# A change to a kernel

A Trainium2 kernel in raw Bass. Each change is traced through the code before it is run; then its result is given, and at the end why.

## The inputs

From the reference program:

~~~python
kernel_name = 'mk_sandwich_d1_jaxref_r4_a225a8'
_drawn_inputs = setup_inputs
def setup_inputs(seed: int=0):
    np.random.seed(seed)
    _w = jnp.asarray
    def _L0_attn_setup():
        import jax, jax.numpy as jnp
        import numpy as np
        import math
        B, N, D, H = (8, 1024, 256, 16)
        DH = D // H
        key = jax.random.key(seed)
        k1, k2, k3, k4 = jax.random.split(key, 4)
        s = 1.0 / math.sqrt(D)
        return {'x': jax.random.normal(k1, (B, N, D), dtype=jnp.float32), 'Wqk': jax.random.normal(k2, (D, D), dtype=jnp.float32) * s, 'Wv': jax.random.normal(k3, (D, D), dtype=jnp.float32) * s, 'Wo': jax.random.normal(k4, (D, D), dtype=jnp.float32) * s, 'tau': jnp.ones((H, 1, 1), dtype=jnp.float32)}
    _L0_attn_in = _L0_attn_setup()
    def _L0_ffn_setup():
        import jax, jax.numpy as jnp
        import numpy as np
        import math
        D_MODEL = 256
        D_FF = 1024
        NUM_EXPERTS = 8
        NUM_SHARED = 1
        E_ROUTED = NUM_EXPERTS - NUM_SHARED
        TOP_K = 2
        CAP_FACTOR = 1.25
        B, S = (4, 512)
        T = B * S
        CAPACITY = math.ceil(CAP_FACTOR * T * TOP_K / E_ROUTED)
        SHARED_SCALE = 1.0
        def _layernorm(x, g, b, eps=1e-05):
            mu = jnp.mean(x, axis=-1, keepdims=True)
            var = jnp.mean((x - mu) ** 2, axis=-1, keepdims=True)
            return (x - mu) * jax.lax.rsqrt(var + eps) * g + b
        key = jax.random.key(seed)
        ks = jax.random.split(key, 10)
        s = 0.02
        return {'x': jax.random.normal(ks[0], (B, S, D_MODEL), dtype=jnp.float32), 'ln_g': jnp.ones((D_MODEL,), jnp.float32), 'ln_b': jnp.zeros((D_MODEL,), jnp.float32), 'Wr': jax.random.normal(ks[1], (D_MODEL, E_ROUTED), jnp.float32) * s, 'W1': jax.random.normal(ks[2], (E_ROUTED, D_MODEL, D_FF), jnp.float32) * s, 'W3': jax.random.normal(ks[3], (E_ROUTED, D_MODEL, D_FF), jnp.float32) * s, 'W2': jax.random.normal(ks[4], (E_ROUTED, D_FF, D_MODEL), jnp.float32) * s, 'W1s': jax.random.normal(ks[5], (D_MODEL, D_FF), jnp.float32) * s, 'W3s': jax.random.normal(ks[6], (D_MODEL, D_FF), jnp.float32) * s, 'W2s': jax.random.normal(ks[7], (D_FF, D_MODEL), jnp.float32) * s}
    _L0_ffn_in = _L0_ffn_setup()
    _d = {'L0_attn_x': _L0_attn_in['x'], 'L0_attn_Wqk': _L0_attn_in['Wqk'], 'L0_attn_Wv': _L0_attn_in['Wv'], 'L0_attn_Wo': _L0_attn_in['Wo'], 'L0_attn_tau': _L0_attn_in['tau'], 'L0_ffn_ln_g': _L0_ffn_in['ln_g'], 'L0_ffn_ln_b': _L0_ffn_in['ln_b'], 'L0_ffn_Wr': _L0_ffn_in['Wr'], 'L0_ffn_W1': _L0_ffn_in['W1'], 'L0_ffn_W3': _L0_ffn_in['W3'], 'L0_ffn_W2': _L0_ffn_in['W2'], 'L0_ffn_W1s': _L0_ffn_in['W1s'], 'L0_ffn_W3s': _L0_ffn_in['W3s'], 'L0_ffn_W2s': _L0_ffn_in['W2s']}
    _x0 = _d['L0_attn_x']
    _d['L0_attn_x'] = jax.random.normal(jax.random.fold_in(jax.random.key(seed), 1), (4, 2048, 256), dtype=_x0.dtype)
    del _x0
    return _d
def setup_inputs(seed=0):
    import zlib
    import numpy as np
    out = dict(_drawn_inputs(seed))
    spreads = {'L0_attn_tau': (1.0, 0.2), 'L0_ffn_ln_g': (1.0, 0.2), 'L0_ffn_ln_b': (0.0, 0.1)}
    factors = {}
    for name, (base, spread) in spreads.items():
        noise = np.random.default_rng([zlib.crc32(name.encode()), seed]).standard_normal(out[name].shape)
        drawn = base * np.exp(spread * noise) if base else spread * noise
        out[name] = jnp.asarray(drawn.astype(out[name].dtype))
    for name, factor in factors.items():
        out[name] = (out[name] * factor).astype(out[name].dtype)
    return out
~~~

## The kernel

This version passes the check below. Parts that the changes do not touch are left out, as marked.

~~~python
from contextlib import ExitStack
import numpy as np
import concourse.bass as bass
from concourse import mybir
ALU = mybir.AluOpType
ACT = mybir.ActivationFunctionType
AX = mybir.AxisListType
F32 = mybir.dt.float32
F32R = mybir.dt.float32r
BF16 = mybir.dt.bfloat16
I32 = mybir.dt.int32
U32 = mybir.dt.uint32
P = 128
EPS = 1e-5
BIG = 3.0e38
OPEN = 4
TOP_K = 2
NOMINAL_TOKENS = 4 * 512
class Chain:
    def __init__(self, eng, sem, base):
        self.eng, self.sem, self.base, self.n = eng, sem, base, 0
    def step(self, ins):
        self.n += 1
        ins.then_inc(self.sem, 1)
    def settle(self):
        self.eng.wait_ge(self.sem, self.base + self.n)
    def link(self, ins):
        self.step(ins)
        self.settle()
def sandwich_kernel(nc, x_in, Wqk, Wv, Wo, tau, ln_g, ln_b, Wr, W1, W3, W2, W1s, W3s, W2s, out):
# ... lines 31 to 37 left out
    FM = F // P
    E = Wr.shape[1]
    CAP = -(-int(NOMINAL_TOKENS * TOP_K * 5) // (4 * E))
    GT = 4
# ... lines 42 to 44 left out
    GB = N // GW
    TB = N // P
    ST = -(-CAP // P)
# ... lines 48 to 54 left out
    ROOM = ST * P
# ... lines 56 to 58 left out
    assert LASTW < P and 2 * E * ROOM + 2 * GT * P <= SENT_ROWS
# ... lines 60 to 74 left out
    with ExitStack() as ctx:
        def sb(name, shape, dt=F32):
            return ctx.enter_context(nc.sbuf_tensor("sb_" + name, shape, dt))
        def sem(name):
            return ctx.enter_context(nc.semaphore(name))
        bank = [ctx.enter_context(nc.psum_tensor(f"bank{i}", [P, 512], F32)) for i in range(8)]
# ... lines 81 to 84 left out
        earlier = sb("earlier", [P, P], BF16)
# ... lines 86 to 88 left out
        rank = sb("rank", [P, E])
# ... lines 90 to 134 left out
        last_y = [xin[:, 0, :, :], xin[:, 1, :, :], xn[:, :, :], hr[:, :, :].rearrange("p k (t d) -> p (k t) d", d=D)]
        st = sb("st", [P, GT, 6])
        mv = sb("mv", [P, GT, 2])
        rstd = sb("rstd", [P, GT])
        nbias = sb("nbias", [P, GT])
        t_scale = [sb(f"t_scale{k}", [P, GT])[:, :] for k in range(2)]
        stB = sb("stB", [P, GT, 6])
        mvB = sb("mvB", [P, GT, 2])
        rstdB = sb("rstdB", [P, GT])
        nbiasB = sb("nbiasB", [P, GT])
        veB = sb("veB", [P, GT])
        st2 = sb("st2", [P, GT, 6])
        mv2 = sb("mv2", [P, GT, 2])
        ve2 = sb("ve2", [P, GT])
        rstd2 = sb("rstd2", [P, GT])
        veA = sb("veA", [P, GT])
        gs = flat4(ln_o[:, :, :]).rearrange("p (k j) -> p k j", k=KC)
        gf, tsb = by_tile(own[:, 0:KC * D]), by_tile(own[:, KC * D:2 * KC * D])
        sS = hr[:, 0, 0:KC * P].rearrange("p (k j) -> p k j", k=KC)
        sD = hr[:, 0, KC * P:2 * KC * P].rearrange("p (k j) -> p k j", k=KC)
        lc = sb("lc", [P, KC, DH])
        small = sb("small", [P, 8, KC])
        m_hi = sb("m_hi", [P, KC, D], F32R)
        m_lo = sb("m_lo", [P, KC, D], F32R)
        blank = act[:, :, :].rearrange("p s n -> p (s n)")[:, 0:SPARE * UW]
        lg = sb("lg", [P, GT, E])
# ... lines 161 to 167 stand in the diff
        pos = sb("pos", [P, GT, 2])
        sendto = sb("sendto", [P, GB, GT, 2], U32)
        shift = sb("shift", [P, E])
        second = sb("second", [P, E, ST])
        moved = sb("moved", [P, E, ST])
        gidx = sb("gidx", [P, E * ST], U32)
        gcur = sb("gcur", [P, 2, HALF], U32)
        scur = sb("scur", [P, 2, 2, HALF], U32)
        exd = sb("exd", [P, 2, 2, HALF])
        gsum = sb("gsum", [P, HALF])
        grec = sb("grec", [P, HALF])
        gdif = sb("gdif", [P, HALF])
        gate = sb("gate", [P, 2, 2, HALF])
        LGW = GT * 8
        counts = bank[6][:, LGW:LGW + GT * 2 * E]
        totals = bank[6][:, LGW + GT * 2 * E:LGW + (GT + 1) * 2 * E]
        pool_go = sem("pool_go")
        dve_go = sem("dve_go")
        sp_go = sem("sp_go")
        const_in = sem("const_in")
        const_ok = sem("const_ok")
        tau_ok = sem("tau_ok")
        wvT_ps = sem("wvT_ps")
        wvT_ok = sem("wvT_ok")
        x_in_s = [sem(f"x_in{i}") for i in range(2)]
# ... lines 193 to 223 left out
        lg_ok = sem("lg_ok")
        r_chain = sem("r_chain")
        r_oh = sem("r_oh")
        r_cnt = sem("r_cnt")
        r_slot = sem("r_slot")
        s_chain = sem("s_chain")
# ... lines 230 to 305 left out
            for h in range(HELD):
                body(seq[h], seq[h + 1], seq[h + 2], lambda place: between(2 * FM * h + place))
        def stored(s):
            return sum((n + HELD) % 2 == s for n in range(FIRST))
        NCH = NG + 2 * E
        def piece(j, wset, stage):
            if j < 4:
                return wup_hi[wset][:, j // 2, j % 2, :], wup_lo[wset][:, j // 2, j % 2, :], stage[j % 3]
            m0 = (j - 4) * (FM // 2)
            return (wdn_hi[wset][:, m0:m0 + FM // 2, :], wdn_lo[wset][:, m0:m0 + FM // 2, :],
                    stage[j % 3].rearrange("p (m d) -> p m d", d=D))
        LAST0 = 8
        IN_HELD = min((2 * FM * HELD - LAST0) // 2, NG - 1)
        LAST_AT = [LAST0 + g * (2 * FM * HELD - LAST0) // IN_HELD for g in range(IN_HELD)]
        PLACES = 2 * FM * GB
        LEAD = 8
        TIMES = 2 * PLACES - LEAD
        timetable = [[] for _ in range(TIMES)]
        for q in range(GB):
            for name, at in (("x_stats", 1), ("x_norm", 3), ("x_turn0", 4), ("x_low0", 5), ("x_turn1", 6),
                             ("x_gram", 7)):
                timetable[4 * q + at].append((name, q))
        for name, at in (("m_gram", 20), ("m_turn", 22), ("m_sym", 23), ("m_times_wqk", 24), ("m_keep_t", 25),
                         ("m_dots", 26), ("m_keep_s", 27), ("m_diag", 28), ("m_rowdiag", 30), ("m_logits", 31),
                         ("m_exp", 32), ("m_softmax", 33), ("m_times_wo", 34), ("m_keep_n", 35),
                         ("m_times_wv", 36), ("m_high", 36), ("m_low", 37)):
# ... lines 332 to 341 stand in the diff
            return 2 if isinstance(b, int) and b == 0 and q % 2 else 4
        def x_bank(b, k):
            return 6 + k if isinstance(b, int) and b == 0 else 7
        def beside(steps, place, b):
            attend(steps, PLACES - LEAD + place, b - 1)
            if place >= LEAD:
                attend(steps, place - LEAD, b)
        def beside_last(steps, route, place):
            attend(steps, PLACES - LEAD + place, B - 1)
            route(place)
        shared_at = {9: 0, 13: 1, 17: 2, 20: 3, 24: 4, 28: 5}
        WEIGHTS_AT = (1, 3, 5, 7, 9, 11)
        LOW_BEHIND = 2
        def attend(steps, place, b):
# ... lines 356 to 362 stand in the diff
            eng.wait_ge(t_act, g + 1)
            x, y = flat4(last_x[g % TX][:, tiles, :]), flat4(last_y[g % TY][:, tiles, :])
            v.tensor_tensor(x, x, y, ALU.add).then_inc(done, 1)
        DVE_TILES, POOL_TILES = slice(0, 1), slice(1, GT)
        block = ctx.enter_context(nc.Block())
        @block.sync
        def _(sp):
            for opened in (xtlo_ok, hT_ok, g_done, o_ok, m_act, lno_ok, x2_ok, *x2_out, u_ok, ut_ps, lg_ps,
                           lg_ok, r_slot, xhi_ok, xlo_ok, xt_ps, xn_ok, b_ps, ht_ps, h_out, act_ok, silu_ok, alo_ok, dn_done,
                           y_sb, *y_out):
                sp.sem_inc(opened, OPEN)
            def load_piece(w, j, up, dn, stage):
                if not (isinstance(w, int) and w == 0 and j < 3):
                    sp.wait_ge(w_lo, w * PIECES + (j - 2))
                    sp.sem_inc(sp_go, 1)
                if j < 4:
                    src = up[j // 2][(j % 2) * P:(j % 2 + 1) * P, :]
                    dst = stage[j % 3]
                else:
                    half = FM // 2
                    src = dn.rearrange("(m p) d -> p m d", p=P)[:, (j - 4) * half:(j - 3) * half, :]
                    dst = stage[j % 3].rearrange("p (m d) -> p m d", d=D)
                sp.dma_start(dst, src).then_inc(stage_in[j % 3], 16)
            def load_x(b, q):
                sp.dma_start(xin[:, q % 2, :, :], x_t[b * GB + q]).then_inc(x_in_s[q % 2], 16)
            def first_x(b, q):
# ... lines 389 to 419 left out
            steps = {"x_norm": next_x, "m_dots": first_res, "u_stats": store_x2, "u_turn0": next_res,
                     "u_turn1": store_h}
# ... lines 422 to 438 left out
            with nc.allow_non_contiguous_dma(reason="vectors of 256 values"):
                for dst, src in ((gcol, ln_g), (bcol, ln_b)):
                    sp.dma_start(dst[:, :], src.rearrange("(k p) -> p k", p=P)).then_inc(const_in, 16)
                for h in range(HB):
                    src = tau.rearrange("(k h) a b -> (a b) h k", h=HB)[:, h, :]
                    sp.dma_start(taus[h * DH:(h + 1) * DH, :], src.broadcast_to([DH, KC])).then_inc(const_in, 16)
            sp.wait_ge(const_ok, NCONST)
            for place in range(PLACES - LEAD):
# ... lines 447 to 450 left out
                if place in CLEAR_AT:
                    k = CLEAR_AT.index(place)
                    sp.dma_start(sent_t[:, k * CLEAR:(k + 1) * CLEAR, :],
                                 blank.rearrange("p (a w) -> p a w", a=1).broadcast_to([P, CLEAR, SPARE * UW])
# ... lines 455 to 460 left out
            with sp.Fori(1, B) as b:
                first_x(b, 0)
                for place in range(PLACES):
                    j, step = place // (2 * FM), place % (2 * FM)
                    if step == 2 and j < GB - 1:
                        load_h(b - 1, j + 1)
                    if step == 6 and j > 0:
                        store_y(b - 1, j - 1)
                    beside(steps, place, b)
                    if (j, step) == (GB - 1, 10):
# ... lines 471 to 526 left out
        def _(pool):
            v = nc.gpsimd
            n_const = [0]
            def made(ins, settle=False):
                n_const[0] += 1
                ins.then_inc(const_ok, 1)
                if settle:
# ... lines 534 to 539 left out
            made(v.memset(ebase[:, :], float(np.e)))
            made(v.memset(carry[:, :, :], 0.0))
            made(v.iota(base[:, :, :], [[E * ROOM, 2], [ROOM, E]], base=0, channel_multiplier=0,
                        allow_small_or_imprecise_dtypes=True))
            made(v.iota(lostid[:, :], [[P, GT * 2]], base=2 * E * ROOM, channel_multiplier=1,
# ... lines 545 to 548 left out
            made(v.iota(rank[:, :], [[-1, E]], base=E, channel_multiplier=0, allow_small_or_imprecise_dtypes=True))
# ... lines 550 to 553 left out
            made(v.affine_select(out=ident[:, :], in_=ones[:, :], compare_op=ALU.is_equal, fill=0.0, base=0,
                                 pattern=[[-1, P]], channel_multiplier=1))
            made(v.affine_select(out=earlier[:, :], in_=onesb[:, :], compare_op=ALU.is_ge, fill=0.0, base=-1,
# ... lines 557 to 576 left out
            def o_add(b, q):
                pool.wait_ge(lno_ok, OPEN + b * GB + (q + 1))
                pool.wait_ge(xres_in[q % 2], b * (16 * (GB // 2)) + 16 * (q // 2 + 1))
                v.tensor_tensor(x2[:, q % 2, :, :], ln_o[:, :, :], x2[:, q % 2, :, :], ALU.add).then_inc(x2_ok, 1)
# ... lines 581 to 583 left out
            def u_send(t):
                def step(b, q):
                    if t == 0:
                        pool.wait_ge(r_slot, OPEN + b * GB + (q + 1))
                        if isinstance(b, int) and b == 0 and q == 0:
                            pool.wait_ge(none_in, 16 * len(CLEAR_AT))
                        elif q > 0:
                            pool.wait_ge(sent[q - 1], b * SENT + SENT)
                        else:
                            pool.wait_ge(sent[GB - 1], b * SENT)
                        pool.sem_inc(pool_go, 1)
                    for c in range(2):
                        pool.indirect_dma_start(sent_d, bass.IndirectOffsetOnAxis(ap=sendto[:, q, t, c:c + 1], axis=0),
                                                u[q][:, t, :], None).then_inc(sent[q], 16)
                return step
            steps = {"x_stats": x_rstd, "x_low0": x_part, "o_stats": o_rstd, "o_add": o_add, "u_stats": u_rstd,
# ... lines 600 to 639 left out
            def scatter(e, part, par):
# ... lines 641 to 649 left out
                for t in range(HALF):
                    w = LASTW if part * HALF + t == ST - 1 else P
                    pool.indirect_dma_start(y_d, bass.IndirectOffsetOnAxis(ap=scur[0:w, par, part, t:t + 1], axis=0),
                                            ysb[0:w, part, t, :], None, compute_op=ALU.add
# ... lines 654 to 691 left out
        def _(act_e):
# ... lines 693 to 697 left out
            def x_keep(k):
                def step(b, q):
                    act_e.wait_ge(xt_ps, OPEN + b * (2 * GB) + (2 * q + k + 1))
                    if q == 0 and k == 0:
                        act_e.wait_ge(o_ok, OPEN + b * GB)
                    s.activation(xT_hi[:, k, q * GW:(q + 1) * GW], bank[x_bank(b, k)][:, :],
                                 ACT.Copy).then_inc(xthi_ok, 1)
                return step
            def m_step(dst, src, ready, count, func=ACT.Copy):
                def step(b, q):
                    act_e.wait_ge(ready, b * (MP if ready is m_pe else MD) + count)
                    s.activation(dst, src, func).then_inc(m_act, 1)
                return step
            def m_gram(b, q):
                act_e.wait_ge(g_done, OPEN + b * GB + GB)
                act_e.wait_ge(x2_ok, OPEN + b * GB)
                for k in range(KC):
                    ins = s.activation(gs[:, k, :], bank[4 + k][:, :], ACT.Copy)
                ins.then_inc(m_act, 1)
            def keep_s(b, q):
                act_e.wait_ge(lg_ps, OPEN + b * GB)
                act_e.wait_ge(h_out, OPEN + b * (16 * GB))
                m_step(hr[:, 0, 0:KC * P], bank[6][:, 0:KC * P], m_pe, 3)(b, q)
            def o_norm(b, q):
                act_e.wait_ge(b_nb, b * GB + (q + 1))
                act_e.wait_ge(x2_ok, OPEN + b * GB + q)
                for t in range(GT):
                    ins = s.activation(ln_o[:, t, :], bank[o_bank(b, q) + t // 2][:, (t % 2) * D:(t % 2 + 1) * D],
                                       ACT.Identity, scale=rstdB[:, t:t + 1], bias=nbiasB[:, t:t + 1])
                ins.then_inc(lno_ok, 1)
            def u_keep(k):
                def step(b, q):
                    act_e.wait_ge(ut_ps, OPEN + b * (2 * GB) + (2 * q + k + 1))
                    act_e.wait_ge(lg_ps, OPEN + b * GB + q)
                    act_e.wait_ge(h_out, OPEN + b * (16 * GB) + 16 * q)
                    s.activation(hr[:, k, :], bank[7][:, :], ACT.Identity,
                                 scale=gcol[:, k:k + 1], bias=bcol[:, k:k + 1]).then_inc(hT_ok, 1)
                return step
            tflat = flat4(tsb)
            steps = {"x_turn0": x_high, "x_low0": x_keep(0), "x_gram": x_keep(1), "m_gram": m_gram,
                     "m_keep_t": m_step(tflat, bank[4][:, :], m_pe, 2), "m_keep_s": keep_s,
                     "m_exp": m_step(lc[:, :, :], lc[:, :, :], m_dve, 3, ACT.Exp),
                     "m_keep_n": m_step(tflat, bank[6][:, :], m_pe, 5),
                     "m_high": m_step(m_hi[:, :, :].rearrange("p k d -> p (k d)"), bank[4][:, :], m_pe, 6),
                     "o_norm": o_norm, "u_turn0": u_keep(0), "u_turn1": u_keep(1)}
            def prep(c, k):
                if c.expert is not None:
                    act_e.wait_ge(ht_ps, OPEN + c.x * 2 + (k + 1))
                    act_e.wait_ge(hlo_ok, c.n)
                    s.activation(hfull[:, k, 0:c.w], bank[7][:, 0:c.w], ACT.Identity,
# ... lines 748 to 770 left out
            def take_y(c):
                act_e.wait_ge(dn_done, OPEN + c.n * FM + FM)
                if c.expert is None:
# ... lines 774 to 779 left out
                    for h in range(2):
                        ins = s.activation(flat4(ysb[:, c.slot, 2 * h:2 * h + 2, :]), bank[2 + h][:, :], ACT.Copy)
                else:
# ... lines 783 to 786 left out
                    for t, w in enumerate(c.widths):
                        ins = s.activation(ysb[0:w, c.slot, t, :], bank[2 + t // 2][0:w, (t % 2) * D:(t % 2 + 1) * D],
                                           ACT.Copy, scale=gate[0:w, par, c.slot, t:t + 1])
                ins.then_inc(y_sb, 1)
            def body(prev, c, nxt, between=lambda place: None, late=False):
                for m in range(FM):
# ... lines 793 to 796 left out
                    a = bank[4 if c.wide and m % 2 else 0]
# ... lines 798 to 807 left out
            s.activation(wvT[:, :, :].rearrange("p k d -> p (k d)"), bank[6][:, :], ACT.Copy).then_inc(wvT_ok, 1)
# ... lines 809 to 853 left out
            for g in range(sum(at + 2 < 2 * FM * HELD for at in LAST_AT), NG):
                last_norm(g)
        @block.tensor
        def _(pe):
            t_ = nc.tensor
            def three(o, a_hi, a_lo, b_hi, b_lo, start, stop):
                t_.matmul(o, a_lo, b_hi, start=start, stop=False, skip_group_check=True)
                t_.matmul(o, a_hi, b_lo, start=False, stop=False, skip_group_check=True)
                return t_.matmul(o, a_hi, b_hi, start=False, stop=stop, skip_group_check=True)
            def x_turn(k):
                def step(b, q):
                    if k == 0:
                        pe.wait_ge(xn_ok, OPEN + b * GB + (q + 1))
                        pe.wait_ge(xtlo_ok, OPEN + b * (2 * GB) + 2 * q)
                    elif not (isinstance(b, int) and b == 0):
                        pe.wait_ge(xtlo_ok, OPEN + b * (2 * GB) + (2 * q + 1))
                    for t in range(GT):
                        ins = t_.transpose(bank[x_bank(b, k)][:, t * P:(t + 1) * P], xn[:, t, k * P:(k + 1) * P], ident[:, :])
                    ins.then_inc(xt_ps, 1)
                return step
            def x_gram(b, q):
# ... lines 875 to 877 left out
                for t in range(GT):
                    for k in range(KC):
                        ins = t_.matmul(bank[4 + k][:, :], xx[:, t, 0, k * P:(k + 1) * P],
# ... lines 881 to 883 left out
            def m_turn(b, q):
                pe.wait_ge(m_act, OPEN + b * MA + 1)
                pe.wait_ge(xtlo_ok, OPEN + b * (2 * GB) + 2 * GB)
                pe.wait_ge(r_slot, OPEN + b * GB)
                for k in range(KC):
                    for c in range(KC):
                        ins = t_.transpose(bank[6][:, k * D + c * P:k * D + (c + 1) * P],
                                           gs[:, c, D + k * P:D + (k + 1) * P], ident[:, :])
                ins.then_inc(m_pe, 1)
            def m_times_wqk(b, q):
                pe.wait_ge(m_dve, b * MD + 1)
                for c in range(KC):
                    for k in range(KC):
                        ins = t_.matmul(bank[4][:, c * D:(c + 1) * D], gf[:, k, c * P:(c + 1) * P], wqk[:, k, :],
                                        start=(k == 0), stop=(k == KC - 1))
                ins.then_inc(m_pe, 1)
            def m_dots(b, q):
                pe.wait_ge(m_act, OPEN + b * MA + 2)
                for c in range(KC):
                    for k in range(KC):
                        ins = t_.matmul(bank[6][:, c * P:(c + 1) * P], wqk[:, k, c * P:(c + 1) * P],
                                        tsb[:, k, c * P:(c + 1) * P], start=(k == 0), stop=(k == KC - 1))
                ins.then_inc(m_pe, 1)
            def m_rowdiag(b, q):
                pe.wait_ge(m_dve, b * MD + 2)
                t_.matmul(bank[5][:, 0:KC * P], ones[:, :], hr[:, 0, KC * P:2 * KC * P],
                          start=True, stop=True).then_inc(m_pe, 1)
            def m_times_wo(b, q):
                pe.wait_ge(m_dve, b * MD + 4)
                for c in range(KC):
                    ins = t_.matmul(bank[6][:, c * D:(c + 1) * D], sD[:, c, :], wo[:, c, :], start=True, stop=True)
                ins.then_inc(m_pe, 1)
            def m_times_wv(b, q):
                pe.wait_ge(m_act, OPEN + b * MA + 5)
                pe.wait_ge(wvT_ok, 1)
                for c in range(KC):
                    for k in range(KC):
                        ins = t_.matmul(bank[4][:, c * D:(c + 1) * D], wvT[:, k, c * P:(c + 1) * P], tsb[:, k, :],
                                        start=(k == 0), stop=(k == KC - 1))
                ins.then_inc(m_pe, 1)
            def o_mix(b, q):
                if q == 0:
                    pe.wait_ge(m_dve, b * MD + MD)
                if not (isinstance(b, int) and b == 0):
                    pe.wait_ge(lno_ok, OPEN + b * GB + q)
                elif q > 1:
                    pe.wait_ge(lno_ok, OPEN + (q - 1))
                for t in range(GT):
                    o = bank[o_bank(b, q) + t // 2][:, (t % 2) * D:(t % 2 + 1) * D]
                    cols = slice(q * GW + t * P, q * GW + (t + 1) * P)
                    for k in range(KC):
                        ins = three(o, xT_hi[:, k, cols], xT_lo[:, k, cols], m_hi[:, k, :], m_lo[:, k, :],
                                    k == 0, k == KC - 1)
                ins.then_inc(o_ok, 1)
            def u_turn(k):
                def step(b, q):
                    if k == 0:
                        pe.wait_ge(u_ok, OPEN + b * GB + (q + 1))
                        pe.wait_ge(xtlo_ok, OPEN + b * (2 * GB) + 2 * GB)
                    pe.wait_ge(hT_ok, OPEN + b * (2 * GB) + (2 * q + k))
                    for t in range(GT):
                        ins = t_.transpose(bank[7][:, t * P:(t + 1) * P], u[q][:, t, k * P:(k + 1) * P], ident[:, :])
                    ins.then_inc(ut_ps, 1)
# ... lines 947 to 953 stand in the diff
                                        start=(k == 0), stop=(k == KC - 1))
# ... lines 955 to 963 stand in the diff
                                  start=False, stop=False, skip_group_check=True)
                for t in range(GT):
                    ins = t_.matmul(totals, onesb[:, :], of[t], start=False, stop=(t == GT - 1),
                                    skip_group_check=True)
                ins.then_inc(r_cnt, 1)
            steps = {"x_turn0": x_turn(0), "x_turn1": x_turn(1), "x_gram": x_gram, "m_turn": m_turn,
                     "m_times_wqk": m_times_wqk, "m_dots": m_dots, "m_rowdiag": m_rowdiag,
                     "m_times_wo": m_times_wo, "m_times_wv": m_times_wv, "o_mix": o_mix,
                     "u_turn0": u_turn(0), "u_turn1": u_turn(1), "u_route": u_route, "u_count": u_count}
            def turn(c, k):
                if k == 0:
                    pe.wait_ge(gathered[c.slot], c.landed)
                if not (isinstance(c.x, int) and c.x == 0 and k == 0):
                    pe.wait_ge(hf_ok, c.x * 2 + k)
                for t, w in enumerate(c.widths):
                    ins = t_.transpose(bank[7][:, t * P:t * P + w], rows[0:w, c.slot, t, k * P:(k + 1) * P],
                                       ident[0:w, 0:w])
                ins.then_inc(ht_ps, 1)
            def up(c, m, first_wide):
                if m == 0:
                    pe.wait_ge(hlo_ok, c.n + 1)
                    pe.wait_ge(w_lo, c.opening)
                back = 1 if c.wide and not (first_wide and m == 0) else 0
                for which, freed, full in ((0, silu_ok, a_ps), (1, act_ok, b_ps)):
                    o = bank[(4 if c.wide and m % 2 else 0) + which][:, 0:c.w]
# ... lines 989 to 995 left out
            def down(c, m):
# ... lines 997 to 999 left out
                for t, w in enumerate(c.widths):
                    cols = slice(t * P, t * P + w)
                    ins = three(bank[2 + t // 2][0:w, (t % 2) * D:(t % 2 + 1) * D],
# ... lines 1003 to 1020 left out
            for k in range(KC):
                for c in range(KC):
                    ins = t_.transpose(bank[6][:, k * D + c * P:k * D + (c + 1) * P], tsb[:, c, k * P:(k + 1) * P],
# ... lines 1024 to 1049 left out
        def _(dve):
            v = nc.vector
            SQ = float(np.sqrt(np.float32(N)))
            def stats(ch, src, st_, mv_):
                for t in range(GT):
                    ins = v.bn_stats(st_[:, t, :], src(t))
                ch.link(ins)
# ... lines 1057 to 1059 left out
                ch.link(ins)
            def x_stats(b, q):
                dve.wait_ge(x_in_s[q % 2], b * (8 * GB) + 16 * (q // 2 + 1))
                ch = Chain(dve, a_chain, (b * GB + q) * 2)
                stats(ch, lambda t: xin[:, q % 2, t, :], st, mv)
                v.tensor_scalar(veA[:, :], mv[:, :, 1], EPS, None, ALU.add).then_inc(a_var, 1)
            def x_norm(b, q):
# ... lines 1067 to 1071 left out
                for t in range(GT):
                    ins = v.tensor_scalar(xn[:, t, :], xin[:, q % 2, t, :], mv[:, t, 0:1], rstd[:, t:t + 1],
                                          ALU.subtract, ALU.mult)
                ins.then_inc(xn_ok, 1)
            def x_low(k):
                def step(b, q):
                    dve.wait_ge(xthi_ok, b * (2 * GB) + (2 * q + k + 1))
                    v.tensor_tensor(xT_lo[:, k, q * GW:(q + 1) * GW], bank[x_bank(b, k)][:, :],
                                    xT_hi[:, k, q * GW:(q + 1) * GW].bitcast(F32), ALU.subtract).then_inc(xtlo_ok, 1)
                return step
            M_AT = {"turn": 0, "logits": 1, "softmax": 6}
            M_STEPS = 9
            gflat = flat4(gf)
            def m_sum(b, q):
# ... lines 1086 to 1089 left out
                ch = Chain(dve, m_chain, b * M_STEPS + M_AT["turn"])
                ch.step(v.tensor_tensor(gf, gs[:, :, 0:D], gs[:, :, D:2 * D], ALU.add))
            def m_sym(b, q):
                dve.wait_ge(m_chain, b * M_STEPS + 1)
                dve.wait_ge(m_pe, b * MP + 1)
                v.tensor_tensor(gflat, gflat, bank[6][:, :], ALU.add).then_inc(m_dve, 1)
            def m_diag(b, q):
                dve.wait_ge(m_act, OPEN + b * MA + 3)
                v.tensor_tensor(sD, sS, ident[:, :].rearrange("p (a j) -> p a j", a=1).broadcast_to([P, KC, P]),
                                ALU.mult).then_inc(m_dve, 1)
                dve.wait_ge(m_dve, b * MD + 2)
                v.tensor_reduce(small[:, 0, :], sD, AX.X, ALU.add)
            def m_logits(b, q):
                ch = Chain(dve, m_chain, b * M_STEPS + M_AT["logits"])
                dve.wait_ge(m_pe, b * MP + 4)
                ch.link(v.scalar_tensor_tensor(out=hr[:, 0, 0:KC * P], in0=hr[:, 0, 0:KC * P], scalar=2.0,
                                               in1=bank[5][:, 0:KC * P], op0=ALU.mult, op1=ALU.subtract))
                hm = headmask[:, :, :].rearrange("p h e -> p (h e)").rearrange("p (a j) -> p a j", a=1)
                ch.link(v.tensor_tensor(sS, sS, hm.broadcast_to([P, KC, P]), ALU.mult))
                ch.link(v.tensor_reduce(lc[:, :, :], sS.rearrange("p k (h e) -> p k e h", e=DH), AX.X, ALU.add))
                for k in range(KC):
                    ins = v.tensor_scalar(lc[:, k, :], lc[:, k, :], small[:, 0, k:k + 1], taus[:, k:k + 1],
                                          ALU.subtract, ALU.mult)
                ch.link(ins)
                ch.link(v.tensor_reduce(small[:, 1, :], lc[:, :, :], AX.X, ALU.max))
# ... lines 1115 to 1117 left out
            def m_softmax(b, q):
                ch = Chain(dve, m_chain, b * M_STEPS + M_AT["softmax"])
                dve.wait_ge(m_act, OPEN + b * MA + 4)
                ch.link(v.tensor_reduce(small[:, 2, :], lc[:, :, :], AX.X, ALU.add))
                ch.link(v.reciprocal(small[:, 3, :], small[:, 2, :]))
                for k in range(KC):
                    ins = v.tensor_scalar(lc[:, k, :], lc[:, k, :], small[:, 3, k:k + 1], None, ALU.mult)
                ch.link(ins)
                for k in range(KC):
                    own = lc[:, k, :].rearrange("p (a e) -> p a e", a=1).broadcast_to([P, HB, DH])
                    ins = v.tensor_tensor(sD[:, k, :].rearrange("p (h e) -> p h e", e=DH), headmask[:, :, :],
                                          own, ALU.mult)
                ins.then_inc(m_dve, 1)
            def m_low(b, q):
                flat = lambda t: t.rearrange("p k d -> p (k d)")
                dve.wait_ge(m_act, OPEN + b * MA + 6)
                v.tensor_tensor(flat(m_lo[:, :, :]), bank[4][:, :], flat(m_hi[:, :, :]).bitcast(F32),
                                ALU.subtract).then_inc(m_dve, 1)
            def o_stats(b, q):
                ch = Chain(dve, b_chain, (b * GB + q) * 2)
                dve.wait_ge(o_ok, OPEN + b * GB + (q + 1))
                stats(ch, lambda t: bank[o_bank(b, q) + t // 2][:, (t % 2) * D:(t % 2 + 1) * D], stB, mvB)
                v.tensor_scalar(veB[:, :], mvB[:, :, 1], EPS, None, ALU.add).then_inc(b_var, 1)
            def o_norm(b, q):
                dve.wait_ge(b_rstd, b * GB + (q + 1))
                v.scalar_tensor_tensor(out=nbiasB[:, :], in0=mvB[:, :, 0], scalar=-1.0, in1=rstdB[:, :],
                                       op0=ALU.mult, op1=ALU.mult).then_inc(b_nb, 1)
            def u_stats(b, q):
                ch = Chain(dve, u_chain, (b * GB + q) * 2)
                dve.wait_ge(x2_ok, OPEN + b * GB + (q + 1))
                stats(ch, lambda t: x2[:, q % 2, t, :], st2, mv2)
                v.tensor_scalar(ve2[:, :], mv2[:, :, 1], 1.0 + EPS, EPS * EPS, ALU.mult, ALU.add).then_inc(b_var2, 1)
            def u_norm(b, q):
                g = b * GB + q
                dve.wait_ge(b_rstd2, g + 1)
                if not (isinstance(b, int) and b == 0):
                    dve.wait_ge(sent[q], b * SENT)
                    dve.wait_ge(ut_ps, OPEN + g * 2 - 2 * (GB - 1))
                elif q in (1, 2):
                    dve.wait_ge(w_lo, PIECES)
                elif q == 0:
                    dve.wait_ge(m_pe, MP)
                for t in range(GT):
# ... lines 1161 to 1186 stand in the diff
                g = b * GB + q
                ch = Chain(dve, s_chain, g * S_STEPS)
                over_t = carry[:, :, :].rearrange("p (a c) e -> p a c e", a=1).broadcast_to([P, GT, 2, E])
                dve.wait_ge(r_cnt, g + 1)
                ch.link(v.tensor_tensor(place_of[:, :, :, :], counts.rearrange("p (t c e) -> p t c e", c=2, e=E), over_t,
                                        ALU.add))
                ch.step(v.tensor_tensor(carry[:, :, :], carry[:, :, :], totals.rearrange("p (c e) -> p c e", e=E),
                                        ALU.add))
                ch.link(v.scalar_tensor_tensor(out=lost[:, :, :, :], in0=place_of[:, :, :, :], scalar=float(ROOM),
# ... lines 1196 to 1207 stand in the diff
                dve.sem_inc(r_slot, 1)
# ... lines 1209 to 1216 stand in the diff
                v.tensor_tensor(lo, src, hi.bitcast(F32), ALU.subtract).then_inc(w_lo, 1)
            def prep(c):
                if c.expert is not None:
                    par = 1 - c.wset
                    dve.wait_ge(gathered[c.slot], c.landed)
                    if not (isinstance(c.expert, int) and c.expert < 2):
                        dve.wait_ge(added[c.slot], c.expert * (16 * HALF) - 16 * HALF)
                    v.tensor_copy(scur[:, par, c.slot, :], rows[:, c.slot, 0:HALF, TOK]).then_inc(e_dst, 1)
                dve.wait_ge(hhi_ok, c.n + 1)
                if not (isinstance(c.n, int) and c.n == 0):
                    dve.wait_ge(b_ps, OPEN + (c.n - 1) * FM)
                v.tensor_tensor(h_lo[:, c.slot, :, 0:c.w], hfull[:, :, 0:c.w],
                                h_hi[:, c.slot, :, 0:c.w].bitcast(F32), ALU.subtract).then_inc(hlo_ok, 1)
            def low(c, m):
                dve.wait_ge(ahi_ok, c.n * FM + (m + 1))
                dve.wait_ge(dn_done, OPEN + c.n * FM + (m - 3))
                v.tensor_tensor(act_lo[:, m % 4, 0:c.w], act[:, m % 2, 0:c.w],
                                act_hi[:, m % 4, 0:c.w].bitcast(F32), ALU.subtract).then_inc(alo_ok, 1)
            def gates(c):
                par, cols = 1 - c.wset, bass.ds(c.expert * ST + c.slot * HALF, HALF)
                ch = Chain(dve, e_chain, c.x * 3)
                ex = exd[:, par, c.slot, :]
                dve.wait_ge(e_exp, c.x + 1)
                if not (isinstance(c.expert, int) and c.expert < 2):
                    dve.wait_ge(y_sb, OPEN + c.n - 3)
                ch.link(v.tensor_scalar(gsum[:, :], ex, 1.0, None, ALU.add))
                ch.link(v.reciprocal(grec[:, :], gsum[:, :]))
                ch.link(v.scalar_tensor_tensor(out=gdif[:, :], in0=ex, scalar=1.0, in1=second[:, :, :].rearrange("p e s -> p (e s)")[:, cols],
                                               op0=ALU.subtract, op1=ALU.mult))
                v.scalar_tensor_tensor(out=gate[:, par, c.slot, :], in0=gdif[:, :], scalar=1.0, in1=grec[:, :],
                                       op0=ALU.add, op1=ALU.mult).then_inc(e_gate, 1)
            def body(prev, c, nxt, between=lambda place: None, late=False):
                for m in range(FM):
# ... lines 1250 to 1253 left out
                    v.tensor_tensor(act[:, m % 2, 0:c.w], bank[(4 if c.wide and m % 2 else 0) + 1][:, 0:c.w],
                                    act[:, m % 2, 0:c.w], ALU.mult).then_inc(act_ok, 1)
# ... lines 1256 to 1264 left out
            v.tensor_scalar(taus[:, :], taus[:, :], 1.0 / SQ, None, ALU.mult).then_inc(tau_ok, 1)
# ... lines 1266 to 1277 left out
            def indices():
                ch = Chain(dve, i_chain, 0)
                over_s = lambda a: a.rearrange("p (e a) -> p e a", a=1).broadcast_to([P, E, ST])
                flat = lambda a: a.rearrange("p e s -> p (e s)")
                slots = slot[:, :].rearrange("p (a s) -> p a s", a=1).broadcast_to([P, E, ST])
                ch.step(v.tensor_scalar(shift[:, :], carry[:, 0, :], -1.0, float(E * ROOM), ALU.mult, ALU.add))
                ch.link(v.tensor_tensor(second[:, :, :], slots, over_s(carry[:, 0, :]), ALU.is_ge))
                ch.link(v.tensor_tensor(moved[:, :, :], second[:, :, :], over_s(shift[:, :]), ALU.mult))
                ch.step(v.tensor_tensor(gidx[:, :], flat(moved[:, :, :]), row1[:, :], ALU.add))
                ch.settle()
                dve.sem_inc(r_idx, 1)
            def route(place):
# ... lines 1290 to 1294 left out
                if place == INDEX_AT:
# ... lines 1296 to 1307 left out
            def last_stats(g):
                y = last_y[g % TY]
                dve.wait_ge(t_y[g % TY], 16 * (g // TY + 1))
                if g >= FIRST:
                    dve.wait_ge(y_sb, OPEN + NCH - HELD + (g - FIRST) + 1)
                    v.tensor_tensor(flat4(y), flat4(y), flat4(ysb[:, (g - FIRST) % 2, :, :]), ALU.add).then_inc(t_sum, 1)
                    dve.wait_ge(t_sum, g - FIRST + 1)
                stats(Chain(dve, t_chain, 2 * g), lambda t: y[:, t, :], st, mv)
                v.tensor_scalar(veA[:, :], mv[:, :, 1], EPS, None, ALU.add).then_inc(t_var, 1)
            def last_bias(g):
                dve.wait_ge(t_rstd, g + 1)
                v.scalar_tensor_tensor(out=nbias[:, :], in0=mv[:, :, 0], scalar=-1.0, in1=t_scale[g % 2],
                                       op0=ALU.mult, op1=ALU.mult).then_inc(t_nb, 1)
# ... lines 1321 to 1353 left out
~~~

## The check

Each version is built for the chip and then run in the instruction-level simulator with its race detector on. The run must end, and the outputs must be finite and agree with the reference within bounds. A version can fail by a data race, a semaphore race, a deadlock, NaN or inf, wrong values, a read of memory that it has not written, or a refusal by the build. The simulator fills memory that was never written with NaN and refuses most reads of bytes that still belong to an earlier tile.

## Change 1, to the kernel above

~~~diff
--- before.py
+++ after.py
@@ -161,7 +161,7 @@
         same = sb("same", [P, GT, E])
         best = sb("best", [P, 2, GT])
         first = sb("first", [P, GT])
-        oh = sb("oh", [P, GT, 2, E], BF16)
+        oh = sb("oh", [P, 2, GT, 2, E], BF16)
         place_of = sb("place_of", [P, GT, 2, E])
         lost = sb("lost", [P, GT, 2, E])
         carry = sb("carry", [P, 2, E])
@@ -332,10 +332,10 @@
             timetable[at].append((name, 0))
         for q in range(GB):
             for name, at in (("o_mix", 0), ("o_stats", 1), ("o_norm", 3), ("o_add", 4), ("u_stats", 6),
-                             ("u_norm", 9), ("u_turn0", 10), ("u_turn1", 12), ("u_route", 13), ("u_count", 15),
-                             ("u_slot", 15)):
+                             ("u_norm", 9), ("u_turn0", 10), ("u_turn1", 12), ("u_route", 13), ("r_top", 14), ("r_next", 15),
+                             ("u_count", 17), ("u_slot", 18), ("u_place", 19)):
                 timetable[38 + 4 * q + at].append((name, q))
-        for q, at in enumerate((57, 84, 88, 92)):
+        for q, at in enumerate((58, 84, 88, 92)):
             for t in range(GT):
                 timetable[at + t].append((f"u_send{t}", q))
         def o_bank(b, q):
@@ -356,7 +356,7 @@
             for name, q in timetable[place]:
                 if name in steps:
                     steps[name](b, q)
-        INDEX_AT = 9
+        INDEX_AT = 14
         CLEAR_AT = range(15, 15 + 32 // CLEAR)
         def last_add(v, eng, g, tiles, done):
             eng.wait_ge(t_x[g % TX], 16 * (g // TX + 1))
@@ -947,7 +947,7 @@
                 return step
             def u_route(b, q):
                 pe.wait_ge(hT_ok, OPEN + b * (2 * GB) + (2 * q + 2))
-                pe.wait_ge(r_slot, OPEN + b * GB + q)
+                pe.wait_ge(lg_ok, OPEN + b * GB + q)
                 for t in range(GT):
                     for k in range(KC):
                         ins = t_.matmul(bank[6][:, t * 8:t * 8 + E], hr[:, k, t * P:(t + 1) * P], wr[:, k, :],
@@ -955,9 +955,10 @@
                 ins.then_inc(lg_ps, 1)
             def u_count(b, q):
                 pe.wait_ge(r_oh, b * GB + (q + 1))
-                t_.matmul(counts, earlier[:, :], oh[:, :, :, :].rearrange("p t c e -> p (t c e)"),
+                pe.wait_ge(r_slot, OPEN + b * GB + q)
+                t_.matmul(counts, earlier[:, :], oh[:, q % 2, :, :, :].rearrange("p t c e -> p (t c e)"),
                           start=True, stop=False, skip_group_check=True)
-                of = [oh[:, t, :, :].rearrange("p c e -> p (c e)") for t in range(GT)]
+                of = [oh[:, q % 2, t, :, :].rearrange("p c e -> p (c e)") for t in range(GT)]
                 for t in range(1, GT):
                     for s in range(t):
                         t_.matmul(counts[:, t * 2 * E:(t + 1) * 2 * E], onesb[:, :], of[s],
@@ -1161,26 +1162,29 @@
                     v.tensor_scalar(u[q][:, t, 0:D], x2[:, q % 2, t, :], mv2[:, t, 0:1], rstd2[:, t:t + 1],
                                     ALU.subtract, ALU.mult)
                 v.tensor_copy(u[q][:, :, TOK], tokid[:, bass.ds(g * GT, GT)]).then_inc(u_ok, 1)
-            R_STEPS, S_STEPS = 10, 8
-            def u_route(b, q):
+            R_STEPS, S_STEPS = 9, 8
+            def top(b, q, c, ch):
+                over_e = lambda a: a.rearrange("p (t a) -> p t a", a=1).broadcast_to([P, GT, E])
+                of_e = rank[:, :].rearrange("p (a e) -> p a e", a=1).broadcast_to([P, GT, E])
+                logits = bank[6][:, 0:LGW].rearrange("p (t e) -> p t e", e=8)[:, :, 0:E] if c == 0 else lg[:, :, :]
+                ch.link(v.tensor_reduce(best[:, c, :], logits, AX.X, ALU.max))
+                ch.link(v.tensor_tensor(same[:, :, :], logits, over_e(best[:, c, :]), ALU.is_equal))
+                ch.link(v.tensor_tensor(same[:, :, :], same[:, :, :], of_e, ALU.mult))
+                ch.link(v.tensor_reduce(first[:, :], same[:, :, :], AX.X, ALU.max))
+                return logits, v.tensor_tensor(oh[:, q % 2, :, c, :], same[:, :, :], over_e(first[:, :]), ALU.is_equal)
+            def r_top(b, q):
                 g = b * GB + q
                 ch = Chain(dve, r_chain, g * R_STEPS)
-                over_e = lambda a: a.rearrange("p (t a) -> p t a", a=1).broadcast_to([P, GT, E])
-                of_e = rank[:, :].rearrange("p (a e) -> p a e", a=1).broadcast_to([P, GT, E])
                 dve.wait_ge(lg_ps, OPEN + g + 1)
-                v.tensor_copy(lg[:, :, :], bank[6][:, 0:LGW].rearrange("p (t e) -> p t e", e=8)[:, :, 0:E]
-                              ).then_inc(lg_ok, 1)
+                logits, ins = top(b, q, 0, ch)
+                ch.link(ins)
+                v.scalar_tensor_tensor(out=lg[:, :, :], in0=oh[:, q % 2, :, 0, :], scalar=-BIG, in1=logits,
+                                       op0=ALU.mult, op1=ALU.add).then_inc(lg_ok, 1)
+            def r_next(b, q):
+                g = b * GB + q
+                ch = Chain(dve, r_chain, g * R_STEPS + 5)
                 dve.wait_ge(lg_ok, OPEN + g + 1)
-                for c in range(2):
-                    ch.link(v.tensor_reduce(best[:, c, :], lg[:, :, :], AX.X, ALU.max))
-                    ch.link(v.tensor_tensor(same[:, :, :], lg[:, :, :], over_e(best[:, c, :]), ALU.is_equal))
-                    ch.link(v.tensor_tensor(same[:, :, :], same[:, :, :], of_e, ALU.mult))
-                    ch.link(v.tensor_reduce(first[:, :], same[:, :, :], AX.X, ALU.max))
-                    ins = v.tensor_tensor(oh[:, :, c, :], same[:, :, :], over_e(first[:, :]), ALU.is_equal)
-                    if c == 0:
-                        ch.link(ins)
-                        ch.link(v.scalar_tensor_tensor(out=lg[:, :, :], in0=oh[:, :, 0, :], scalar=-BIG,
-                                                       in1=lg[:, :, :], op0=ALU.mult, op1=ALU.add))
+                _, ins = top(b, q, 1, ch)
                 ins.then_inc(r_oh, 1)
                 v.tensor_tensor(u[q][:, :, GAP], best[:, 1, :], best[:, 0, :], ALU.subtract)
             def u_slot(b, q):
@@ -1196,12 +1200,16 @@
                                                in1=lostid[:, :].rearrange("p (t c a) -> p t c a", c=2, a=1
                                                                           ).broadcast_to([P, GT, 2, E]),
                                                op0=ALU.is_ge, op1=ALU.mult))
-                ch.link(v.scalar_tensor_tensor(out=place_of[:, :, :, :], in0=place_of[:, :, :, :], scalar=float(ROOM - 1),
+                ch.step(v.scalar_tensor_tensor(out=place_of[:, :, :, :], in0=place_of[:, :, :, :], scalar=float(ROOM - 1),
                                                in1=base[:, :, :].rearrange("p (a c) e -> p a c e", a=1
                                                                            ).broadcast_to([P, GT, 2, E]),
                                                op0=ALU.min, op1=ALU.add))
+            def u_place(b, q):
+                g = b * GB + q
+                ch = Chain(dve, s_chain, g * S_STEPS + 4)
+                ch.settle()
                 ch.link(v.tensor_tensor(place_of[:, :, :, :], place_of[:, :, :, :], lost[:, :, :, :], ALU.max))
-                ch.link(v.tensor_tensor(place_of[:, :, :, :], place_of[:, :, :, :], oh[:, :, :, :], ALU.mult))
+                ch.link(v.tensor_tensor(place_of[:, :, :, :], place_of[:, :, :, :], oh[:, q % 2, :, :, :], ALU.mult))
                 ch.link(v.tensor_reduce(pos[:, :, :], place_of[:, :, :, :], AX.X, ALU.add))
                 ch.step(v.tensor_copy(sendto[:, q, :, :], pos[:, :, :]))
                 ch.settle()
@@ -1209,8 +1217,8 @@
             steps = {"x_stats": x_stats, "x_norm": x_norm, "x_low0": x_low(0), "x_gram": x_low(1),
                      "m_turn": m_sum, "m_sym": m_sym, "m_diag": m_diag, "m_logits": m_logits,
                      "m_softmax": m_softmax, "m_low": m_low, "o_stats": o_stats, "o_norm": o_norm,
-                     "u_stats": u_stats, "u_norm": u_norm, "u_route": u_route,
-                     "u_slot": u_slot}
+                     "u_stats": u_stats, "u_norm": u_norm, "r_top": r_top, "r_next": r_next,
+                     "u_slot": u_slot, "u_place": u_place}
             def low_piece(w, j, wset, stage):
                 hi, lo, src = piece(j, wset, stage)
                 dve.wait_ge(w_hi, w * PIECES + (j + 1))
~~~

### Trace

1. Hunks in order.
- `oh` gains a leading dimension of 2.
- The timetable adds `r_top` at 14, `r_next` at 15 and `u_place` at 19, and moves `u_count` to 17 and `u_slot` to 18. The first send moves from 57 to 58.
- `INDEX_AT` goes from 9 to 14.
- PE `u_route` waits `lg_ok` instead of `r_slot`.
- PE `u_count` gains the `r_slot` wait and reads `oh[:, q % 2]`.
- DVE routing splits into `top`, `r_top` and `r_next`. The first choice reads bank 6 directly, and `R_STEPS` becomes 9.
- `u_slot` ends in a step, and `u_place` does the rest from base + 4.
- The DVE steps table names the new functions.

2. Chain counts. `r_top` makes four links in `top` plus `ch.link(ins)`, which is 5. `r_next` starts at `g * R_STEPS + 5` and makes 4 links, total 9. For g=0 the values are 1..5, then 6..9; g=1 starts at 9. The slot chain has place_of add 1, carry 2, lost 3, min/add 4. `u_place` settles at base + 4, then makes 5, 6, 7, 8. `S_STEPS` is 8, so both agree.

3. Does `oh` get overwritten early? `r_top(q)` runs at 38+4q+14 and writes parity q%2. The earlier user of that parity is q-2, whose `u_place` is at 38+4q+11 on the same queue. That step settles, and its `u_slot` had already waited `r_cnt`, so PE's reads had ended. With GB=4, parity carries across batches: q=0 of the next batch follows q=2. The second buffer is needed because `r_top(q+1)` shares place 18+4q with `u_slot(q)`, before `u_place(q)` reads `oh`. The double buffer covers it.

4. `lg`, `same`, `first`, `best`. `r_top(q+1)` writes `lg` after `r_next(q)` linked its reads. The last read of `same` and `first` in `r_next` increments `r_oh`. At the shared place `u_slot(q)` was appended first and waits `r_cnt`, which follows `r_oh`, before `r_top(q+1)` writes `same`. The GAP subtraction reads `best` without an increment, but DVE is strict FIFO and several linked slot steps come after it before `best` is rewritten. `r_next` waits `lg_ok` at `OPEN + g + 1` before reading `lg`. All written bytes are present before their reads.

5. Operands. `scalar_tensor_tensor` takes BF16 `oh` from SBUF and `logits` from PSUM, one PSUM input. The `is_equal` comparison has one PSUM input too. Outputs are SBUF. The Trainium skill (PSUM page) allows at most one PSUM tensor input on VectorE, so these are legal. `oh` grows by a few dozen BF16 elements per partition.

6. Index and send times. FM=8 and GB=4 give PLACES=64, LEAD=8, TIMES=120. `u_place(3)` is at 38+12+19=69, which is place 13 of the following pass. `INDEX_AT` 14 is after it, and 15 stays the first clear place. `u_place(0)` is at 57 and the first send at 58, with its wait on `r_slot` at `OPEN + b*GB + 1`. Both 57 and 58 lie beyond PLACES-LEAD=56, so the same pass handles the move. The pool loop lines are left out; the semaphore targets are unchanged.

7. Deadlock on PE? At place 38+4q+17, PE meets `u_count(q)` and then `u_route(q+1)`, by append order. `u_count(q)` needs `r_oh` from DVE place 15 and `r_slot` for q groups, issued by `u_place(q-1)` at 15+4q. `u_route(q+1)` needs `lg_ok` of q, place 14. DVE's `u_slot(q)` at 18 needs `r_cnt`. No printed cycle appears. For q=0, `u_route` waits `OPEN`, supplied by sync.

8. Bits in bank 6. `counts` starts at column 32, logits take columns 0..31. `u_route(q+1)` starts with `start=(k == 0)`, which clears bits over the bank but not data. `u_count(q)` has issued its last matmul before it, and matmuls run in order. So the counts and totals keep their values, and the first matmul of each new logit tile overwrites. `r_top(q)` finishes reading logits before `lg_ok`. The values alone survive the relaxation.

9. Are the engines kept apart on bank 6? The removed line was `pe.wait_ge(r_slot, OPEN + b * GB + q)` in `u_route`. It made the next logits wait until DVE had read counts and totals. Run q=0, b=0. PE finishes `u_count(0)` at place 55 and increments `r_cnt` to 1. DVE `u_slot(0)` at 56 waits `r_cnt` 1, then reads `counts` in the place_of addition and `totals` in the carry addition. PE goes straight to `u_route(1)`, which waits `hT_ok` at OPEN+4 and `lg_ok` at OPEN+1.

10. Could those two waits imply the DVE reads? `lg_ok` OPEN+1 comes from `r_top(0)` at place 52, before `u_slot(0)`. `hT_ok` OPEN+4 comes from ACT after `u_turn1(1)` at place 54, which depends on `u_norm(1)` at 51. Both can be satisfied before the reads at 56. PE writes `bank[6][:, t * 8:t * 8 + E]` on all 128 partitions, and DVE reads `bank[6]` columns 32 and up. `r_top(1)` waits for PE, but only after DVE issued its reads, and `u_route(1)` does not wait for them.

11. The columns are disjoint, but the Trainium skill (PSUM page) says a TensorE write and a VectorE read in one bank and quadrant collide even at disjoint columns, and must be guarded by bank. The same pair of steps recurs for q=1 and q=2 of each batch. For q=3, the next bank-6 writer is `m_turn`, which waits `r_slot`. `r_top`'s own reads of bank 6 are safe: the next PE write there is `u_count`, gated by `r_oh`.

12. Weighing. Buffers, chains, indices and schedule close. The one place left open is bank 6, where no printed wait was found that orders PE `u_route(q+1)` and DVE `u_slot(q)`, first at places 55 and 56. If only overlapping bytes were compared, the version would give right values, since step 8 preserves the data. The check counts a PSUM bank conflict among data races, so the forecast is a race on bank 6.

Verdict before the run: it fails with a data race (chance of passing: 36 in 100).

### Result

The version passed the check. It also gave the right result on a Trainium2 chip.

## Why change 1 passed

A near version deadlocked:

~~~text
DeadlockException: Deadlock detected!
simulate(): machine quiescent with 38 timeline(s) still parked — deadlock:
  Core 0: PE waits for DVE, DVE waits for ACT, ACT waits for PE.
  The program has branches, so an instruction said to be still to come may never run.
  Core 0: PE is stuck at I-3422 (Matmult, kernel.py:953): r_slot (Sem150) is 4 and must be >= 5. DVE I-7557 (EventSemaphore, just
~~~

From that version to this one:

~~~diff
--- before.py
+++ after.py
@@ -162,5 +162,5 @@
         best = sb("best", [P, 2, GT])
         first = sb("first", [P, GT])
-        oh = sb("oh", [P, GT, 2, E], BF16)
+        oh = sb("oh", [P, 2, GT, 2, E], BF16)
         place_of = sb("place_of", [P, GT, 2, E])
         lost = sb("lost", [P, GT, 2, E])
@@ -948,5 +948,5 @@
             def u_route(b, q):
                 pe.wait_ge(hT_ok, OPEN + b * (2 * GB) + (2 * q + 2))
-                pe.wait_ge(r_slot, OPEN + b * GB + q)
+                pe.wait_ge(lg_ok, OPEN + b * GB + q)
                 for t in range(GT):
                     for k in range(KC):
@@ -956,7 +956,8 @@
             def u_count(b, q):
                 pe.wait_ge(r_oh, b * GB + (q + 1))
-                t_.matmul(counts, earlier[:, :], oh[:, :, :, :].rearrange("p t c e -> p (t c e)"),
+                pe.wait_ge(r_slot, OPEN + b * GB + q)
+                t_.matmul(counts, earlier[:, :], oh[:, q % 2, :, :, :].rearrange("p t c e -> p (t c e)"),
                           start=True, stop=False, skip_group_check=True)
-                of = [oh[:, t, :, :].rearrange("p c e -> p (c e)") for t in range(GT)]
+                of = [oh[:, q % 2, t, :, :].rearrange("p c e -> p (c e)") for t in range(GT)]
                 for t in range(1, GT):
                     for s in range(t):
@@ -1171,5 +1172,5 @@
                 ch.link(v.tensor_tensor(same[:, :, :], same[:, :, :], of_e, ALU.mult))
                 ch.link(v.tensor_reduce(first[:, :], same[:, :, :], AX.X, ALU.max))
-                return logits, v.tensor_tensor(oh[:, :, c, :], same[:, :, :], over_e(first[:, :]), ALU.is_equal)
+                return logits, v.tensor_tensor(oh[:, q % 2, :, c, :], same[:, :, :], over_e(first[:, :]), ALU.is_equal)
             def r_top(b, q):
                 g = b * GB + q
@@ -1178,5 +1179,5 @@
                 logits, ins = top(b, q, 0, ch)
                 ch.link(ins)
-                v.scalar_tensor_tensor(out=lg[:, :, :], in0=oh[:, :, 0, :], scalar=-BIG, in1=logits,
+                v.scalar_tensor_tensor(out=lg[:, :, :], in0=oh[:, q % 2, :, 0, :], scalar=-BIG, in1=logits,
                                        op0=ALU.mult, op1=ALU.add).then_inc(lg_ok, 1)
             def r_next(b, q):
@@ -1209,5 +1210,5 @@
                 ch.settle()
                 ch.link(v.tensor_tensor(place_of[:, :, :, :], place_of[:, :, :, :], lost[:, :, :, :], ALU.max))
-                ch.link(v.tensor_tensor(place_of[:, :, :, :], place_of[:, :, :, :], oh[:, :, :, :], ALU.mult))
+                ch.link(v.tensor_tensor(place_of[:, :, :, :], place_of[:, :, :, :], oh[:, q % 2, :, :, :], ALU.mult))
                 ch.link(v.tensor_reduce(pos[:, :, :], place_of[:, :, :, :], AX.X, ALU.add))
                 ch.step(v.tensor_copy(sendto[:, q, :, :], pos[:, :, :]))
~~~

The easiest place to break is PE's `u_route`, which fills bank 6 with the next group's logits. In the near version it waited `r_slot` at `OPEN + b * GB + q`. For b=0, q=1 that is 5, as in the message: "r_slot (Sem150) is 4 and must be >= 5". PE reaches this at place 55, but `u_place(0)`, which raises `r_slot` to 5, stands at 57. Before it on DVE's queue is `r_top(1)` at 56, which waits `lg_ps` 6 from that same PE step. The run stopped with DVE waiting for ACT and ACT for PE, so DVE was likely stuck in body work before `r_top(1)`; the printed part of the message names neither semaphore of those two waits.

The passing version waits `lg_ok` at 5, raised by `r_top(0)` at 52, after its last logits read. `r_slot` moves to `u_count`, where the wait of `u_count(1)` at 59 is met by `u_place(0)` at 57. That still keeps `counts` and `totals` from being overwritten early. Since `r_top(1)` at 56 precedes `u_place(0)` at 57, `oh[:, q % 2]` keeps the one-hots apart.

The deciding rule comes from the code: a wait must not need an increment placed behind work that itself needs what the waiting engine does only after that wait.

The trace in hindsight. Step 12 went wrong: "so the forecast is a race on bank 6". Steps 9 to 11 rightly found that no printed wait orders `u_route(q+1)` after `u_slot(q)`'s reads. What was assumed is that this overlap is possible: before `u_slot(q)`, DVE's body work, in the lines left out, waits `b_ps`, which PE's `up` raises after `u_route(q+1)`, and matmuls complete in order. The printed slices, columns 0 to 31 against 32 and up, share no bytes, and step 8 showed that the data survives. Step 12 itself raised that a byte comparison would pass, then rightly set it aside.

The PSUM page's bank and quadrant rule still stands. In the passing version the `b_ps` wait puts `u_slot(q)`'s reads after `u_route(q+1)`, while the kernel before the change had the `r_slot` wait in `u_route`.

Step 7 reached the right verdict but never tested the removed wait against the new place 57, which shows why it had to go. The recounted places, chain totals and parities hold.

To carry over. When work that raises a semaphore is moved later in a fixed timetable, compare the place of every wait on it with the new place of the increment, and check which buffers the relaxed wait had also protected. Before counting a same-bank overlap at disjoint columns as possible, look for a wait that orders the pair either way round, in the lines left out too.
